# A change to a kernel

A Trainium2 kernel in raw Bass. Each change is traced through the code before it is run; then its result is given, and at the end why.

## The inputs

The reference program's inputs, by name, type and shape:

~~~text
x: float32 [128, 64, 128]
ctx_1024: float32 [128, 64, 128]
L0_xattn_wq_w: float32 [128, 128]
L0_xattn_wq_b: float32 [128]
L0_xattn_wk_w: float32 [128, 128]
L0_xattn_wk_b: float32 [128]
L0_xattn_wv_w: float32 [128, 128]
L0_xattn_wv_b: float32 [128]
L0_xattn_wc_w: float32 [128, 128]
L0_xattn_wc_b: float32 [128]
L0_ffn_norm_weight: float32 [128]
L0_ffn_router_w: float32 [8, 128]
L0_ffn_sw1: float32 [128, 512]
L0_ffn_sb1: float32 [512]
L0_ffn_sw2: float32 [512, 128]
L0_ffn_sb2: float32 [128]
L0_ffn_ew1: float32 [8, 128, 512]
L0_ffn_eb1: float32 [8, 512]
L0_ffn_ew2: float32 [8, 512, 128]
L0_ffn_eb2: float32 [8, 128]
~~~

## The kernel

This version passes the check below. Parts that the changes do not touch are left out, as marked.

~~~python
from contextlib import ExitStack
import numpy as np
# ... lines 3 to 9 stand in the diff
P = 128
D = 128
HID = 512
HC = HID // P
E = 8
TOPK = 2
HEADS, DEPTH = 16, 8
TOKENS = 128 * 64
SUB = 4
TILE = P * SUB
TILES = TOKENS // TILE
LN_EPS = 1e-5
RMS_EPS = 1e-8
COMB_EPS = 1e-6
SIG_ONE, SIG_ZERO = 16.635532, -88.0
COL_W, COL_ID, ROW = D, D + E, 140
REGION = TOKENS + TILE
PAD_ROW = E * REGION
X_ROWS = PAD_ROW + TILE
XTILES = TOPK * TOKENS // TILE + E - 1
# ... lines 30 to 36 stand in the diff
V_BQ, V_BK, V_BV, V_BC, V_NW, V_SB1, V_SB2 = 0, 1, 2, 3, 4, 5, 5 + HC
VECS = V_SB2 + 1
def constants():
    c = np.zeros((P, CONSTS), np.float32)
    i = np.arange(P)
    c[:, CM_IDENT:CM_IDENT + P] = np.eye(P)
    c[:, CM_BEFORE:CM_BEFORE + P] = i[:, None] < i[None, :]
    c[:, CM_ONES:CM_ONES + P] = 1
# ... lines 45 to 51 stand in the diff
    t[0, TB_UPTO:TB_TILE] = (np.arange(E)[None, :] <= np.arange(E)[:, None]).ravel()
    t[0, TB_TILE:TB_REG] = np.arange(XTILES)
    t[0, TB_REG:] = np.arange(E) * REGION
    return c, t
class Tile:
    def __init__(self, pair, offset):
        self.par = offset % 2
        self.half = pair + offset // 2
        self.n = 2 * pair + offset if isinstance(pair, int) else pair * 2 + offset
        self.static = isinstance(pair, int)
        self.pair, self.offset = pair, offset
    def later(self, k):
        return Tile(self.pair, self.offset + k)
    def at_least(self, k):
        return not self.static or self.n >= k
    def exists(self):
        return not self.static or 0 <= self.n < TILES
def token_kernel(nc, x, ctx_in, wq, wk, wv, wc, vecs, router, sw1, sw2, ew1, ew2, extra, consts, tables,
                 rows_dram, out):
    with ExitStack() as stack:
        def sb(name, shape, dt=F32):
            return stack.enter_context(nc.sbuf_tensor("sb_" + name, shape, dt))
        def bank(name):
            return stack.enter_context(nc.psum_tensor("ps_" + name, [P, TILE], F32))
        def sem(name):
            return stack.enter_context(nc.semaphore(name))
        def pair_of(make, name):
            return [make(f"{name}{k}") for k in range(2)]
        cst = sb("cst", [P, CONSTS])
        tab = sb("tab", [1, TABLES])
        vec = sb("vec", [P, VECS])
        w_q, w_k, w_v, w_c = (sb(n, [P, D]) for n in ("w_q", "w_k", "w_v", "w_c"))
        w_r = sb("w_r", [P, E])
        w_s1 = sb("w_s1", [P, HID])
        w_s2 = sb("w_s2", [P, HC, D])
        x_sb = [sb(f"x{k}", [P, SUB, D]) for k in range(2)]
        c_sb = [sb(f"c{k}", [P, SUB, D]) for k in range(2)]
        xn = sb("xn", [P, SUB, D])
        xnT, ctxT = sb("xnT", [P, TILE]), sb("ctxT", [P, TILE])
        k_exp, k_lin, q_exp, q_lin = (sb(n, [P, TILE]) for n in ("k_exp", "k_lin", "q_exp", "q_lin"))
# ... lines 92 to 100 stand in the diff
        pad = sb("pad", [P, SUB, ROW])
        st = [sb(f"st{k}", [P, SUB, 6]) for k in range(2)]
        mv = [sb(f"mv{k}", [P, SUB, 2]) for k in range(2)]
        spread = [sb(f"spread{k}", [P, SUB]) for k in range(2)]
        neg_mean = [sb(f"neg_mean{k}", [P, SUB]) for k in range(2)]
        rstd = [sb(f"rstd{k}", [P, SUB]) for k in range(2)]
# ... lines 107 to 121 stand in the diff
        slot = [sb(f"slot{k}", [P, TOPK, SUB], I32) for k in range(2)]
        cnt = sb("cnt", [1, E])
        tl_a, tl_n = sb("tl_a", [1, E, TILES]), sb("tl_n", [1, E])
        tl_b, tl_end = sb("tl_b", [1, E, E]), sb("tl_end", [1, E])
        tl_past, tl_used = sb("tl_past", [1, XTILES, E]), sb("tl_used", [1, XTILES, E])
        tl_e, tl_first = sb("tl_e", [1, XTILES]), sb("tl_first", [1, XTILES])
        tl_k, tl_base, tl_row = (sb(n, [1, XTILES]) for n in ("tl_k", "tl_base", "tl_row"))
        row_of, expert_of = sb("row_of", [1, XTILES], I32), sb("expert_of", [1, XTILES], I32)
        pad_at = sb("pad_at", [1, E], I32)
        DEEP = 3
        xb = [sb(f"xb{k}", [P, SUB, ROW]) for k in range(DEEP)]
        w1b = [sb(f"w1b{k}", [P, HID]) for k in range(DEEP)]
        w2b = [sb(f"w2b{k}", [P, HC, D]) for k in range(DEEP)]
        exb = [sb(f"exb{k}", [P, EXTRA]) for k in range(DEEP)]
        yb = [sb(f"yb{k}", [P, SUB, D]) for k in range(DEEP)]
        tok = [sb(f"tok{k}", [P, SUB], I32) for k in range(DEEP)]
        w_pick, w_row = sb("w_pick", [P, SUB, E]), sb("w_row", [P, SUB])
# ... lines 139 to 151 stand in the diff
        x_in, c_in = pair_of(sem, "x_in"), pair_of(sem, "c_in")
        setup = sem("setup")
        ctxT_ps, xT_ps, k_ps, v_ps, q_ps = (sem(n) for n in ("ctxT_ps", "xT_ps", "k_ps", "v_ps", "q_ps"))
        csum_ps, projT_ps, proj_ps = sem("csum_ps"), sem("projT_ps"), sem("proj_ps")
        rank_ps, nT_ps, logit_ps = sem("rank_ps"), sem("nT_ps"), sem("logit_ps")
        h_ps, yT_ps, y_ps, count_ps = sem("h_ps"), sem("yT_ps"), sem("y_ps"), sem("count_ps")
        ctxT_sb, k_parts, q_parts = sem("ctxT_sb"), sem("k_parts"), sem("q_parts")
        xn_sb, rows_sb, e_sb = sem("xn_sb"), sem("rows_sb"), sem("e_sb")
        h_sb, yT_sb, projT_sb = sem("h_sb"), sem("yT_sb"), sem("projT_sb")
        xnT_sb, kT_sb, qT_sb, nT_sb = sem("xnT_sb"), sem("kT_sb"), sem("qT_sb"), sem("nT_sb")
# ... lines 162 to 168 stand in the diff
        power = [sem("power1"), sem("power2")]
        shift_sb = [sem("shift1"), sem("shift2")]
        stored = pair_of(sem, "stored")
        scattered = pair_of(sem, "scattered")
        SCATTERS = TOPK * SUB
        table = sem("table")
        table_done = sem("table_done")
        pads_in = sem("pads_in")
        dummies_in = sem("dummies_in")
        pool_carried = sem("pool_carried")
        xb_in = [sem(f"xb_in{k}") for k in range(DEEP)]
        wb_in = [sem(f"wb_in{k}") for k in range(DEEP)]
        bxT_ps, bh_ps, byT_ps, by_ps = sem("bxT_ps"), sem("bh_ps"), sem("byT_ps"), sem("by_ps")
        bxT_sb, bh_sb, byT_sb, by_sb = sem("bxT_sb"), sem("bh_sb"), sem("byT_sb"), sem("by_sb")
        pick_sb, w_sb = sem("pick_sb"), sem("w_sb")
        added = sem("added")
# ... lines 185 to 197 left out
        def experts(engine, step):
            for u in range(DEEP):
                step(0, u)
            with engine.Fori(1, XTILES // DEEP - 1) as i:
                for u in range(DEEP):
                    step(i, u)
            for u in range(DEEP):
                step(XTILES // DEEP - 1, u)
        assert XTILES % DEEP == 0
        def carry_wait_dve():
            nc.vector.memset(carried[:, 1:2], 0.0)
# ... lines 209 to 215 left out
        def _(sp):
# ... lines 217 to 226 left out
            def store(t):
                if not t.exists():
                    return
                sp.wait_ge(out_ready, t.n + 1)
                sp.dma_start(out_t[bass.ds(t.n, 1)].rearrange("a p n -> (a p) n"),
                             out_sb[t.par][:]).then_inc(stored[t.par], 16)
            sp.dma_start(x_sb[0][:], x_t[0]).then_inc(x_in[0], 16)
            sp.dma_start(cst[:], consts).then_inc(consts_in, 16)
            sp.dma_start(c_sb[0][:], c_t[0]).then_inc(c_in[0], 16)
            sp.dma_start(vec[:], vecs).then_inc(weights_in, 16)
            for dst, src in ((w_k, wk), (w_v, wv), (w_q, wq), (w_c, wc), (w_r, router), (w_s1, sw1)):
                sp.dma_start(dst[:], src).then_inc(weights_in, 16)
            sp.dma_start(w_s2[:], sw2.rearrange("(c p) o -> p c o", p=P)).then_inc(weights_in, 16)
            sp.dma_start(tab[:], tables).then_inc(weights_in, 16)
            sp.dma_start(x_sb[1][:], x_t[1]).then_inc(x_in[1], 16)
            sp.dma_start(c_sb[1][:], c_t[1]).then_inc(c_in[1], 16)
            sp.wait_ge(setup, 1)
            sp.dma_start(rows_dram[PAD_ROW:PAD_ROW + TILE].rearrange("(p s) n -> p (s n)", s=SUB),
                         pad[:]).then_inc(pads_in, 16)
# ... lines 246 to 256 stand in the diff
                             pad[:]).then_inc(pads_in, 16)
# ... lines 258 to 278 stand in the diff
            mm, tr = nc.tensor.matmul, nc.tensor.transpose
            pe.wait_ge(consts_in, 16)
            pe.wait_ge(weights_in, 16 * 9)
            def turn(dst, src, width=D):
                for s in range(SUB):
                    last = tr(dst[:, s * P:(s + 1) * P], src(s), ident)
# ... lines 285 to 290 stand in the diff
                        pe.wait_ge(projT_sb, t.n)
                    turn(ps_ctxT, lambda s: c_sb[t.par][:, s, :]).then_inc(ctxT_ps, 1)
                    pe.wait_ge(xn_sb, t.n + 1)
# ... lines 294 to 346 stand in the diff
                turn(pb_xT, lambda s: xb[u][:, s, 0:D]).then_inc(bxT_ps, 1)
            def turn_out(i, u):
                j = i * DEEP + u
                pe.wait_ge(byT_sb, j + 1)
                if not isinstance(i, int) or j > 0:
                    pe.wait_ge(by_sb, j)
                turn(pb_y, lambda s: yT[:, s * P:(s + 1) * P]).then_inc(by_ps, 1)
            def expert_step(i, u):
                j = i * DEEP + u
# ... lines 356 to 377 left out
        def _(act):
            fn = nc.scalar.activation
            def feature(col):
                return vec[:, col:col + 1]
            def normalise(which, dst, src):
                for s in range(SUB):
                    last = fn(dst(s), src(s), ACT.Identity, bias=shift[which][:, s:s + 1],
                              scale=rstd[which][:, s:s + 1])
                return last
            def norm_x(t):
                if t.exists():
                    act.wait_ge(shift_sb[0], t.n + 1)
                    normalise(0, lambda s: xn[:, s, :], lambda s: x_sb[t.par][:, s, :]).then_inc(xn_sb, 1)
# ... lines 391 to 423 stand in the diff
                    fn(projT[:], ps_projT[:], ACT.Identity, bias=feature(V_BC)).then_inc(projT_sb, 1)
            pipeline(act, step)
            def expert_step(i, u):
                j = i * DEEP + u
                act.wait_ge(wb_in[u], 16 * 3 * (i + 1))
                for c in range(HC):
                    act.wait_ge(bh_ps, j * HC + c + 1)
                    fn(hT[:, c, :], pb_h[c][:], ACT.Relu, bias=exb[u][:, COL_B1 + c:COL_B1 + c + 1]
# ... lines 432 to 434 left out
        def _(pool):
            def scatter(t, which):
                for s in range(SUB):
                    pool.indirect_dma_start(
                        rows_dram, bass.IndirectOffsetOnAxis(ap=slot[t.par][:, which, s:s + 1], axis=0),
                        rows[t.par][:, s, :], None).then_inc(scattered[t.par], 16)
            def raise_power(which, t):
                pool.wait_ge(spread_sb[which], t.n + 1)
                nc.gpsimd.tensor_tensor(rstd[which][:], spread[which][:], minus_half[:], ALU.pow
                                        ).then_inc(power[which], 1)
                pool.wait_ge(power[which], t.n + 1)
                nc.gpsimd.tensor_tensor(shift[which][:], neg_mean[which][:], rstd[which][:], ALU.mult
                                        ).then_inc(shift_sb[which], 1)
            pool.wait_ge(setup, 1)
# ... lines 449 to 461 stand in the diff
                    scatter(v, 1)
                if t.exists():
                    raise_power(1, t)
            pipeline(pool, step)
            for k in range(2):
                pool.wait_ge(stored[k], 16 * TILES // 2)
            pool.wait_ge(dummies_in, 16)
            def expert_step(i, u):
                j = i * DEEP + u
                pool.wait_ge(by_sb, j + 1)
                if not isinstance(i, int) or j > 0:
                    pool.wait_ge(added, 16 * SUB * j)
# ... lines 474 to 480 left out
        def _(dve):
            v_ = nc.vector
            def feature(col):
                return vec[:, col:col + 1]
            class Steps:
                def __init__(self, sem, n, per):
                    self.sem, self.start, self.k = sem, n * per, 0
                def then(self, ins):
                    ins.then_inc(self.sem, 1)
                    self.k += 1
                def wait(self):
                    dve.wait_ge(self.sem, self.start + self.k)
            STAT_STEPS = 2
            def statistics(which, t, src):
                c = Steps(stat[which], t.n, STAT_STEPS)
                for s in range(SUB):
                    last = v_.bn_stats(st[which][:, s, :], src[:, s, :])
                c.then(last)
                c.wait()
                carry_wait_dve()
                for s in range(SUB):
                    last = v_.bn_aggr(mv[which][:, s, :], st[which][:, s, :])
                c.then(last)
                c.wait()
                if t.at_least(1):
                    dve.wait_ge(shift_sb[which], t.n)
                v_.tensor_scalar(neg_mean[which][:], mv[which][:, :, 0], -1.0, None, ALU.mult)
                if which == 0:
                    scale, eps = 1.0, LN_EPS
                else:
                    scale, eps = 1.0 + RMS_EPS, LN_EPS * RMS_EPS
                v_.tensor_scalar(spread[which][:], mv[which][:, :, 1], scale, eps, ALU.mult, ALU.add
                                 ).then_inc(spread_sb[which], 1)
            def stats_x(t):
                if t.exists():
                    dve.wait_ge(x_in[t.par], 16 * (t.half + 1))
                    statistics(0, t, x_sb[t.par])
# ... lines 518 to 523 stand in the diff
                v_.memset(rows[k][:, :, COL_ID + 1:ROW], 0.0)
            v_.tensor_scalar(rows[1][:, :, COL_ID], id0, float(-TILE), None, ALU.add)
            v_.tensor_scalar(pad[:, :, COL_ID], id0, float(TOKENS), None, ALU.add).then_inc(setup, 1)
            dve.wait_ge(setup, 1)
            stats_x(FIRST)
# ... lines 529 to 607 stand in the diff
                    dve.wait_ge(qkn_sb, t.n + 1)
                    dve.wait_ge(v_ps, t.n + 1)
# ... lines 610 to 656 stand in the diff
                dve.wait_ge(w_sb, j + 1)
                for s in range(SUB):
                    last = v_.tensor_scalar(yb[u][:, s, :], pb_y[:, s * P:(s + 1) * P], w_row[:, s:s + 1], None,
                                            ALU.mult)
                last.then_inc(by_sb, 1)
            def turned(i, u):
                j = i * DEEP + u
                dve.wait_ge(bxT_ps, j + 1)
                v_.tensor_scalar(xnT[:], pb_xT[:], feature(V_NW), None, ALU.mult).then_inc(bxT_sb, 1)
            def expert_step(i, u):
# ... lines 667 to 671 left out
                else:
                    finish(i - (u == 0), (u - 1) % DEEP)
                if not last_tile:
                    turned(i + (u == DEEP - 1), (u + 1) % DEEP)
                dve.wait_ge(xb_in[u], 16 * (i + 1))
                dve.wait_ge(wb_in[u], 16 * 3 * (i + 1))
                v_.tensor_tensor(w_pick[:], xb[u][:, :, COL_W:COL_W + E],
                                 exb[u][:, COL_HOT:COL_HOT + E].unsqueeze(1).to_broadcast([P, SUB, E]), ALU.mult
                                 ).then_inc(pick_sb, 1)
                v_.tensor_copy(tok[u][:], xb[u][:, :, COL_ID])
                dve.wait_ge(pick_sb, j + 1)
                if not first:
                    dve.wait_ge(by_sb, j)
                v_.tensor_reduce(w_row[:], w_pick[:], AX, ALU.add).then_inc(w_sb, 1)
                dve.wait_ge(byT_ps, j + 1)
                v_.tensor_scalar(yT[:], pb_yT[:], exb[u][:, COL_B2:COL_B2 + 1], None, ALU.add
                                 ).then_inc(byT_sb, 1)
                if last_tile:
                    finish(i, u)
            experts(dve, expert_step)
# ... lines 692 to 700 left out
    hot = np.broadcast_to(np.eye(E, dtype=np.float32)[:, None, :], (E, P, E))
    extra = np.concatenate([given(ffn + "eb1").reshape(E, HC, P).transpose(0, 2, 1),
                            given(ffn + "eb2")[:, :, None], hot], axis=2)
# ... lines 704 to 717 left out
    rows_dram = nc.dram_tensor("rows_dram", (X_ROWS, ROW), F32, kind="Internal").ap()
# ... lines 719 to 722 left out
~~~

## The check

Each version is built for the chip and then run in the instruction-level simulator with its race detector on. The run must end, and the outputs must be finite and agree with the reference within bounds. A version can fail by a data race, a semaphore race, a deadlock, NaN or inf, wrong values, a read of memory that it has not written, or a refusal by the build. The simulator fills memory that was never written with NaN and refuses most reads of bytes that still belong to an earlier tile. The race detector takes semaphore waits and drains, with what follows from them, as order. Queue order serves between TensorE's matmuls and transposes, except in the row-tile case below; on another engine it does not order a compute instruction's write after an earlier compute instruction's read, whatever the distance. It also counts as data races, when nothing orders them, two engines on one PSUM bank and 32-partition quadrant, reads included; two matmuls from different row tiles of one tiling mode into one bank and quadrant; and two Pool instructions in which different Q7 cores both read or both write the same 16 partitions, the cores being counted from each operand's start partition. A wait on an engine's compute instruction covers its earlier compute instructions. Most reads of SBUF or PSUM bytes last written under another tensor's name are refused, padding included.

## Change 1, to the kernel above

~~~diff
--- before.py
+++ after.py
@@ -3,7 +3,9 @@
 import concourse.bass as bass
 from concourse import mybir
 F32 = mybir.dt.float32
+BF16 = mybir.dt.bfloat16
 I32 = mybir.dt.int32
+U32 = mybir.dt.uint32
 ALU = mybir.AluOpType
 ACT = mybir.ActivationFunctionType
 AX = mybir.AxisListType.X
@@ -30,7 +32,7 @@
 OUT_ROWS = TOKENS + TILE
 COL_B1, COL_B2, COL_HOT, EXTRA = 0, HC, HC + 1, HC + 1 + E
 CM_IDENT, CM_BEFORE, CM_ONES, CM_HEADS = 0, P, 2 * P, 3 * P
-CS_BASE, CS_ORDER, CS_ID = 4 * P, 4 * P + SUB * E, 4 * P + 2 * SUB * E
+CS_BASE, CS_EXPERT, CS_ID = 4 * P, 4 * P + SUB * E, 4 * P + SUB * E + E
 CONSTS = CS_ID + SUB
 TB_STEP, TB_UPTO, TB_TILE, TB_REG = 0, E * TILES, E * TILES + E * E, E * TILES + E * E + XTILES
 TABLES = TB_REG + E
@@ -45,7 +47,7 @@
     same_place = i[:, None] % DEPTH == i[None, :] % DEPTH
     c[:, CM_HEADS:CM_HEADS + P] = same_place & (i[:, None] // DEPTH <= i[None, :] // DEPTH)
     c[:, CS_BASE:CS_BASE + SUB * E] = np.tile(np.arange(E) * REGION, SUB)
-    c[:, CS_ORDER:CS_ORDER + SUB * E] = np.tile(E - np.arange(E), SUB)
+    c[:, CS_EXPERT:CS_EXPERT + E] = np.arange(E)
     c[:, CS_ID:CS_ID + SUB] = np.arange(TILE).reshape(P, SUB)
     t = np.zeros((1, TABLES), np.float32)
     t[0, TB_STEP:TB_UPTO] = np.tile(np.arange(TILES) * TILE, E)
@@ -92,9 +94,9 @@
         kT, qT = sb("kT", [P, TILE]), sb("qT", [P, TILE])
         k_inv, qk, qkn, attnT = (sb(n, [P, TILE]) for n in ("k_inv", "qk", "qkn", "attnT"))
         projT = sb("projT", [P, TILE])
-        x2 = sb("x2", [P, SUB, D])
+        x2 = [sb(f"x2_{k}", [P, SUB, D]) for k in range(2)]
         rows = [sb(f"rows{k}", [P, SUB, ROW]) for k in range(2)]
-        nT = sb("nT", [P, TILE])
+        nT = [sb(f"nT{k}", [P, TILE]) for k in range(2)]
         hT = sb("hT", [P, HC, TILE])
         yT = sb("yT", [P, TILE])
         out_sb = [sb(f"out{k}", [P, SUB, D]) for k in range(2)]
@@ -107,15 +109,15 @@
         shift = [sb(f"shift{k}", [P, SUB]) for k in range(2)]
         carried = sb("carried", [P, 2])
         minus_half = sb("minus_half", [P, SUB])
-        key, key2, e_neg, den, prob = (sb(n, [P, SUB, E]) for n in ("key", "key2", "e_neg", "den", "prob"))
-        best = sb("best", [P, SUB])
-        hit = sb("hit", [P, SUB, E])
-        ranked = sb("ranked", [P, SUB, E])
+        key, e_neg, den, prob = (sb(n, [P, SUB, E]) for n in ("key", "e_neg", "den", "prob"))
+        sorted_key, sorted_at = sb("sorted_key", [P, SUB, E]), sb("sorted_at", [P, SUB, E], U32)
+        top_at = sb("top_at", [P, SUB, TOPK])
         hot = sb("hot", [P, TOPK, SUB, E])
-        chosen = sb("chosen", [P, SUB, E])
-        score = sb("score", [P, SUB, E])
+        chosen = sb("chosen", [P, SUB, E], BF16)
+        tile_count, seen = sb("tile_count", [P, E]), sb("seen", [P, E], BF16)
+        before_b, ones_b = sb("before_b", [P, P], BF16), sb("ones_b", [P, P], BF16)
+        score = sb("score", [P, SUB, E + 1])
         total, inv_total = sb("total", [P, SUB]), sb("inv_total", [P, SUB])
-        seen = sb("seen", [P, SUB + 1, E])
         place = sb("place", [P, SUB, E])
         placed = sb("placed", [P, TOPK, SUB, E])
         slot_f = sb("slot_f", [P, TOPK, SUB])
@@ -139,13 +141,12 @@
         b = [bank(f"b{k}") for k in range(8)]
         ps_ctxT, ps_xT, ps_k, ps_v, ps_q, ps_csum = b[0], b[1], b[2], b[3], b[4], b[6]
         ps_projT, ps_proj, ps_nT, ps_yT, ps_y = b[0], b[1], b[5], b[4], b[5]
-        ps_h = [b[0], b[1], b[5], b[2]]
+        ps_h = [b[5], b[0], b[1], b[2]]
         ps_logit, ps_rank, ps_count = b[7][:, 0:SUB * E], b[7][:, 64:64 + SUB * E], b[7][:, 128:128 + E]
         pb_xT, pb_h, pb_yT, pb_y = b[0], b[1:5], b[5], b[6]
-        ident, before = cst[:, CM_IDENT:CM_IDENT + P], cst[:, CM_BEFORE:CM_BEFORE + P]
-        ones, heads = cst[:, CM_ONES:CM_ONES + P], cst[:, CM_HEADS:CM_HEADS + P]
+        ident, heads = cst[:, CM_IDENT:CM_IDENT + P], cst[:, CM_HEADS:CM_HEADS + P]
         base = cst[:, CS_BASE:CS_BASE + SUB * E].rearrange("p (s e) -> p s e", s=SUB)
-        order = cst[:, CS_ORDER:CS_ORDER + SUB * E].rearrange("p (s e) -> p s e", s=SUB)
+        expert_no = cst[:, CS_EXPERT:CS_EXPERT + E]
         id0 = cst[:, CS_ID:CS_ID + SUB]
         consts_in = sem("consts_in")
         weights_in = sem("weights_in")
@@ -162,7 +163,7 @@
         inv_sb, qk_sb, qkn_sb, attn_sb = sem("inv_sb"), sem("qk_sb"), sem("qkn_sb"), sem("attn_sb")
         place_sb, placed_sb, slot_f_sb, slot_sb = (sem(n) for n in ("place_sb", "placed_sb", "slot_f_sb", "slot_sb"))
         key_sb, routed, out_ready, x2_sb = sem("key_sb"), sem("routed"), sem("out_ready"), sem("x2_sb")
-        inv_total_sb = sem("inv_total_sb")
+        counted, seen_sb = sem("counted"), sem("seen_sb")
         route = sem("route")
         stat = [sem("stat1"), sem("stat2")]
         spread_sb = [sem("spread1"), sem("spread2")]
@@ -246,11 +247,30 @@
             sp.dma_start(out[TOKENS:OUT_ROWS].rearrange("(p s) n -> p s n", s=SUB),
                          pad[:, :, 0:D]).then_inc(dummies_in, 16)
             def step(t):
-                store(t.later(-1))
+                store(t.later(-2))
                 if t.exists():
                     load(t.later(2))
             pipeline(sp, step)
+            def load_rows(i, u):
+                row = sp.value_load(row_of[0:1, bass.ds(i * DEEP + u, 1)], min_val=0, max_val=PAD_ROW)
+                sp.dma_start(xb[u][:], rows_dram[bass.ds(row, TILE)].rearrange("(p s) n -> p (s n)", s=SUB)
+                             ).then_inc(xb_in[u], 16)
+            def load_weights(i, u):
+                e = sp.value_load(expert_of[0:1, bass.ds(i * DEEP + u, 1)], min_val=0, max_val=E - 1)
+                if not isinstance(i, int) or i > 0:
+                    sp.wait_ge(byT_sb, (i - 1) * DEEP + u + 1)
+                sp.dma_start(w1b[u][:], ew1[bass.ds(e, 1)].rearrange("a p n -> (a p) n")
+                             ).then_inc(wb_in[u], 16)
+                sp.dma_start(w2b[u][:], ew2[bass.ds(e, 1)].rearrange("a (c p) n -> p (a c) n", p=P)
+                             ).then_inc(wb_in[u], 16)
+                sp.dma_start(exb[u][:], extra[bass.ds(e, 1)].rearrange("a p n -> (a p) n")
+                             ).then_inc(wb_in[u], 16)
+            def expert_load(i, u):
+                load_weights(i, u)
+                load_rows(i, u)
             sp.wait_ge(table_done, 1)
+            for u in range(DEEP):
+                load_weights(0, u)
             for e in range(E):
                 at = sp.value_load(pad_at[0:1, e:e + 1], min_val=e * REGION, max_val=e * REGION + TOKENS)
                 sp.dma_start(rows_dram[bass.ds(at, TILE)].rearrange("(p s) n -> p (s n)", s=SUB),
@@ -258,21 +278,11 @@
             sp.wait_ge(pads_in, 16 * (E + 1))
             for k in range(2):
                 sp.wait_ge(scattered[k], SCAT_ALL)
-            def expert_load(i, u):
-                j = i * DEEP + u
-                row = sp.value_load(row_of[0:1, bass.ds(j, 1)], min_val=0, max_val=PAD_ROW)
-                e = sp.value_load(expert_of[0:1, bass.ds(j, 1)], min_val=0, max_val=E - 1)
-                if not isinstance(i, int) or i > 0:
-                    sp.wait_ge(added, 16 * SUB * (j - DEEP + 1))
-                sp.dma_start(xb[u][:], rows_dram[bass.ds(row, TILE)].rearrange("(p s) n -> p (s n)", s=SUB)
-                             ).then_inc(xb_in[u], 16)
-                sp.dma_start(w1b[u][:], ew1[bass.ds(e, 1)].rearrange("a p n -> (a p) n")
-                             ).then_inc(wb_in[u], 16)
-                sp.dma_start(w2b[u][:], ew2[bass.ds(e, 1)].rearrange("a (c p) n -> p (a c) n", p=P)
-                             ).then_inc(wb_in[u], 16)
-                sp.dma_start(exb[u][:], extra[bass.ds(e, 1)].rearrange("a p n -> (a p) n")
-                             ).then_inc(wb_in[u], 16)
-            experts(sp, expert_load)
+            for u in range(DEEP):
+                load_rows(0, u)
+            with sp.Fori(1, XTILES // DEEP) as i:
+                for u in range(DEEP):
+                    expert_load(i, u)
             sp.wait_ge(added, 16 * SUB * XTILES)
         @block.tensor
         def _(pe):
@@ -285,6 +295,29 @@
                 return last
             def step(t):
                 u, v = t.later(-1), t.later(-2)
+                has_u, has_v = u.exists(), v.exists()
+                def hidden(c):
+                    mm(ps_h[c][:], w_s1[:, c * P:(c + 1) * P], nT[v.par][:], start=True, stop=True
+                       ).then_inc(h_ps, 1)
+                if has_v:
+                    pe.wait_ge(routed, v.n + 1)
+                    every = chosen[:].rearrange("p s e -> p (s e)")
+                    by_sub = ps_rank.rearrange("p (s e) -> p s e", s=SUB)
+                    mm(ps_rank, before_b[:], every, start=True, stop=False)
+                    for s in range(SUB - 1):
+                        mm(by_sub[:, s + 1:SUB, :], ones_b[:],
+                           chosen[:, s:s + 1, :].to_broadcast([P, SUB - 1 - s, E]),
+                           start=False, stop=False, skip_group_check=True)
+                    if v.at_least(1):
+                        pe.wait_ge(seen_sb, v.n)
+                    mm(by_sub, ones_b[:], seen[:].unsqueeze(1).to_broadcast([P, SUB, E]),
+                       start=False, stop=True).then_inc(rank_ps, 1)
+                if not t.exists() and not has_u and has_v:
+                    mm(ps_count, ones_b[:], seen[:], start=True, stop=False, skip_group_check=True)
+                    for s in range(SUB):
+                        last = mm(ps_count, ones_b[:], chosen[:, s, :], start=False, stop=(s == SUB - 1),
+                                  skip_group_check=True)
+                    last.then_inc(count_ps, 1)
                 if t.exists():
                     pe.wait_ge(c_in[t.par], 16 * (t.half + 1))
                     if t.at_least(1):
@@ -294,53 +327,55 @@
                     if t.at_least(1):
                         pe.wait_ge(x2_sb, t.n)
                     turn(ps_xT, lambda s: xn[:, s, :]).then_inc(xT_ps, 1)
+                if has_v:
+                    pe.wait_ge(nT_sb, v.n + 1)
+                    if v.at_least(1):
+                        pe.wait_ge(out_ready, v.n)
+                    hidden(0)
+                if t.exists():
                     pe.wait_ge(ctxT_sb, t.n + 1)
                     mm(ps_k[:], w_k[:], ctxT[:], start=True, stop=True).then_inc(k_ps, 1)
-                    mm(ps_v[:], w_v[:], ctxT[:], start=True, stop=True).then_inc(v_ps, 1)
                     pe.wait_ge(xnT_sb, t.n + 1)
                     mm(ps_q[:], w_q[:], xnT[:], start=True, stop=True).then_inc(q_ps, 1)
-                if v.exists() and v.at_least(0):
-                    pe.wait_ge(routed, v.n + 1)
-                    mm(ps_rank, before, chosen[:].rearrange("p s e -> p (s e)"), start=True, stop=False)
-                    mm(ps_rank, ones, seen[:, 0:SUB, :].rearrange("p s e -> p (s e)"), start=False,
-                       stop=True).then_inc(rank_ps, 1)
-                if u.exists() and u.at_least(0):
-                    pe.wait_ge(rows_sb, u.n + 1)
-                    if u.at_least(1):
-                        pe.wait_ge(out_ready, u.n)
-                    turn(ps_nT, lambda s: rows[u.par][:, s, 0:D]).then_inc(nT_ps, 1)
-                if t.exists():
+                    mm(ps_v[:], w_v[:], ctxT[:], start=True, stop=True).then_inc(v_ps, 1)
                     pe.wait_ge(kT_sb, t.n + 1)
                     mm(ps_csum[:], heads, kT[:], start=True, stop=True).then_inc(csum_ps, 1)
-                if u.exists() and u.at_least(0):
+                if has_v:
+                    hidden(1)
+                    hidden(2)
+                    pe.wait_ge(h_sb, v.n * HC + 1)
+                if has_u:
+                    pe.wait_ge(rows_sb, u.n + 1)
+                    turn(ps_nT, lambda s: rows[u.par][:, s, 0:D]).then_inc(nT_ps, 1)
+                if has_v:
+                    if t.exists():
+                        pe.wait_ge(k_parts, t.n + 1)
+                    hidden(3)
+                if has_u:
                     pe.wait_ge(nT_sb, u.n + 1)
                     if u.at_least(1):
                         pe.wait_ge(place_sb, u.n)
                     for s in range(SUB):
-                        last = mm(ps_logit[:, s * E:(s + 1) * E], nT[:, s * P:(s + 1) * P], w_r[:],
+                        last = mm(ps_logit[:, s * E:(s + 1) * E], nT[u.par][:, s * P:(s + 1) * P], w_r[:],
                                   start=True, stop=True)
                     last.then_inc(logit_ps, 1)
-                    for c in range(HC):
-                        mm(ps_h[c][:], w_s1[:, c * P:(c + 1) * P], nT[:], start=True, stop=True
-                           ).then_inc(h_ps, 1)
+                if has_v:
                     if t.exists():
                         pe.wait_ge(q_parts, t.n + 1)
                     for c in range(HC):
-                        pe.wait_ge(h_sb, u.n * HC + c + 1)
+                        pe.wait_ge(h_sb, v.n * HC + c + 1)
                         last = mm(ps_yT[:], w_s2[:, c, :], hT[:, c, :], start=(c == 0), stop=(c == HC - 1))
                     last.then_inc(yT_ps, 1)
                 if t.exists():
                     pe.wait_ge(attn_sb, t.n + 1)
                     mm(ps_projT[:], w_c[:], attnT[:], start=True, stop=True).then_inc(projT_ps, 1)
-                if u.exists() and u.at_least(0):
-                    pe.wait_ge(yT_sb, u.n + 1)
+                if has_v:
+                    pe.wait_ge(yT_sb, v.n + 1)
                     turn(ps_y, lambda s: yT[:, s * P:(s + 1) * P]).then_inc(y_ps, 1)
                 if t.exists():
                     pe.wait_ge(projT_sb, t.n + 1)
                     turn(ps_proj, lambda s: projT[:, s * P:(s + 1) * P]).then_inc(proj_ps, 1)
             pipeline(pe, step)
-            pe.wait_ge(place_sb, TILES)
-            mm(ps_count, ones, seen[:, SUB, :], start=True, stop=True).then_inc(count_ps, 1)
             def turn_in(i, u):
                 j = i * DEEP + u
                 pe.wait_ge(xb_in[u], 16 * (i + 1))
@@ -391,33 +426,45 @@
             act.wait_ge(weights_in, 16 * 9)
             norm_x(FIRST)
             def step(t):
-                u = t.later(-1)
-                has_u = u.exists() and u.at_least(0)
+                u, v = t.later(-1), t.later(-2)
+                has_u, has_v = u.exists(), v.exists()
+                def hidden(c):
+                    act.wait_ge(h_ps, v.n * HC + c + 1)
+                    fn(hT[:, c, :], ps_h[c][:], ACT.Relu, bias=feature(V_SB1 + c)).then_inc(h_sb, 1)
                 if t.exists():
                     act.wait_ge(ctxT_ps, t.n + 1)
                     fn(ctxT[:], ps_ctxT[:], ACT.Copy).then_inc(ctxT_sb, 1)
+                    act.wait_ge(xT_ps, t.n + 1)
+                    fn(xnT[:], ps_xT[:], ACT.Copy).then_inc(xnT_sb, 1)
+                if has_v:
+                    hidden(0)
+                if t.exists():
                     act.wait_ge(k_ps, t.n + 1)
                     fn(k_exp[:], ps_k[:], ACT.Exp, bias=feature(V_BK))
                     fn(k_lin[:], ps_k[:], ACT.Relu, bias=feature(V_BK)).then_inc(k_parts, 1)
+                    act.wait_ge(q_ps, t.n + 1)
+                    fn(q_exp[:], ps_q[:], ACT.Exp, bias=feature(V_BQ))
+                    fn(q_lin[:], ps_q[:], ACT.Relu, bias=feature(V_BQ)).then_inc(q_parts, 1)
                 if has_u:
                     act.wait_ge(shift_sb[1], u.n + 1)
                     if u.at_least(2):
                         act.wait_ge(scattered[u.par], 16 * SCATTERS * u.half)
-                    normalise(1, lambda s: rows[u.par][:, s, 0:D], lambda s: x2[:, s, :]).then_inc(rows_sb, 1)
-                if t.exists():
-                    act.wait_ge(q_ps, t.n + 1)
-                    fn(q_exp[:], ps_q[:], ACT.Exp, bias=feature(V_BQ))
-                    fn(q_lin[:], ps_q[:], ACT.Relu, bias=feature(V_BQ)).then_inc(q_parts, 1)
+                    normalise(1, lambda s: rows[u.par][:, s, 0:D], lambda s: x2[u.par][:, s, :]
+                              ).then_inc(rows_sb, 1)
+                if has_v:
+                    hidden(1)
+                    hidden(2)
                 if has_u:
-                    for c in range(HC):
-                        act.wait_ge(h_ps, u.n * HC + c + 1)
-                        fn(hT[:, c, :], ps_h[c][:], ACT.Relu, bias=feature(V_SB1 + c)).then_inc(h_sb, 1)
-                        if c == 0:
-                            act.wait_ge(key_sb, u.n + 1)
-                            fn(e_neg[:], key[:], ACT.Exp, scale=-1.0).then_inc(e_sb, 1)
+                    act.wait_ge(nT_ps, u.n + 1)
+                    fn(nT[u.par][:], ps_nT[:], ACT.Identity, scale=feature(V_NW)).then_inc(nT_sb, 1)
+                if has_v:
+                    hidden(3)
+                if has_u:
+                    act.wait_ge(key_sb, u.n + 1)
+                    fn(e_neg[:], key[:], ACT.Exp, scale=-1.0).then_inc(e_sb, 1)
                 norm_x(t.later(1))
-                if has_u:
-                    act.wait_ge(yT_ps, u.n + 1)
+                if has_v:
+                    act.wait_ge(yT_ps, v.n + 1)
                     fn(yT[:], ps_yT[:], ACT.Identity, bias=feature(V_SB2)).then_inc(yT_sb, 1)
                 if t.exists():
                     act.wait_ge(projT_ps, t.n + 1)
@@ -449,13 +496,17 @@
             raise_power(0, FIRST)
             def step(t):
                 v = t.later(-2)
-                has_v = v.exists() and v.at_least(0)
+                has_v = v.exists()
                 if has_v:
                     pool.wait_ge(slot_sb, v.n + 1)
                     pool.wait_ge(routed, v.n + 1)
                     pool.wait_ge(rows_sb, v.n + 1)
                     carry_wait_pool(v.n)
                     scatter(v, 0)
+                if t.exists():
+                    pool.wait_ge(qT_sb, t.n + 1)
+                    pool.wait_ge(kT_sb, t.n + 1)
+                    nc.gpsimd.tensor_tensor(qk[:], qT[:], kT[:], ALU.mult).then_inc(qk_sb, 1)
                 if t.later(1).exists():
                     raise_power(0, t.later(1))
                 if has_v:
@@ -518,6 +569,9 @@
             dve.wait_ge(consts_in, 16)
             v_.memset(minus_half[:], -0.5)
             v_.memset(seen[:], 0.0)
+            v_.memset(score[:, :, E:E + 1], COMB_EPS)
+            v_.tensor_copy(before_b[:], cst[:, CM_BEFORE:CM_BEFORE + P])
+            v_.tensor_copy(ones_b[:], cst[:, CM_ONES:CM_ONES + P])
             v_.memset(pad[:, :, 0:COL_ID], 0.0)
             v_.memset(pad[:, :, COL_ID + 1:ROW], 0.0)
             for k in range(2):
@@ -529,79 +583,90 @@
             dve.wait_ge(weights_in, 16 * 9)
             def over_experts(ap):
                 return ap.unsqueeze(2).to_broadcast([P, SUB, E])
-            ROUTE_STEPS = 22
+            ROUTE_STEPS = 10
             def route_tile(u):
-                c = Steps(route, u.n, ROUTE_STEPS)
-                def do(ins):
-                    c.then(ins)
-                    c.wait()
-                for which, keys in ((0, key), (1, key2)):
-                    do(v_.tensor_reduce(best[:], keys[:], AX, ALU.max))
-                    do(v_.tensor_tensor(hit[:], keys[:], over_experts(best[:]), ALU.is_equal))
-                    do(v_.tensor_tensor(ranked[:], hit[:], order, ALU.mult))
-                    do(v_.tensor_reduce(best[:], ranked[:], AX, ALU.max))
-                    do(v_.tensor_tensor(hot[:, which], ranked[:], over_experts(best[:]), ALU.is_equal))
-                    if which == 0:
-                        do(v_.scalar_tensor_tensor(key2[:], hot[:, 0], -1e30, key[:], ALU.mult, ALU.add))
-                do(v_.tensor_tensor(chosen[:], hot[:, 0], hot[:, 1], ALU.add))
-                do(v_.tensor_copy(seen[:, 0, :], seen[:, SUB, :]))
-                for s in range(SUB):
-                    do(v_.tensor_tensor(seen[:, s + 1, :], seen[:, s, :], chosen[:, s, :], ALU.add))
+                start = u.n * ROUTE_STEPS
+                def done(ins):
+                    ins.then_inc(route, 1)
+                def wait(k):
+                    dve.wait_ge(route, start + k)
+                dve.wait_ge(key_sb, u.n + 1)
+                carry_wait_dve()
+                for s in range(SUB):
+                    last = v_.max(sorted_key[:, s, :], key[:, s, :])
+                done(last)
+                wait(1)
+                carry_wait_dve()
+                for s in range(SUB):
+                    last = v_.max_index(sorted_at[:, s, :], sorted_key[:, s, :], key[:, s, :])
+                done(last)
                 dve.wait_ge(e_sb, u.n + 1)
-                do(v_.tensor_scalar(den[:], e_neg[:], 1.0, None, ALU.add))
-                do(v_.reciprocal(prob[:], den[:]))
-                do(v_.tensor_tensor(score[:], prob[:], chosen[:], ALU.mult))
-                do(v_.tensor_reduce(total[:], score[:], AX, ALU.add))
-                do(v_.tensor_scalar(inv_total[:], total[:], COMB_EPS, None, ALU.add))
-                assert c.k == ROUTE_STEPS, c.k
-                v_.reciprocal(total[:], inv_total[:]).then_inc(inv_total_sb, 1)
-                dve.wait_ge(inv_total_sb, u.n + 1)
+                done(v_.tensor_scalar(den[:], e_neg[:], 1.0, None, ALU.add))
+                wait(2)
+                done(v_.tensor_copy(top_at[:], sorted_at[:, :, 0:TOPK]))
+                wait(3)
+                done(v_.reciprocal(prob[:], den[:]))
+                wait(4)
+                four = [P, SUB, TOPK, E]
+                done(v_.tensor_tensor(hot[:].rearrange("p i s e -> p s i e"),
+                                      top_at[:].unsqueeze(3).to_broadcast(four),
+                                      expert_no.unsqueeze(1).unsqueeze(1).to_broadcast(four), ALU.is_equal))
+                wait(6)
+                if u.at_least(1):
+                    dve.wait_ge(rank_ps, u.n)
+                done(v_.tensor_tensor(chosen[:], hot[:, 0], hot[:, 1], ALU.add))
+                wait(7)
+                done(v_.tensor_tensor(score[:, :, 0:E], prob[:], chosen[:], ALU.mult))
+                wait(8)
+                done(v_.tensor_reduce(total[:], score[:], AX, ALU.add))
+                wait(9)
+                done(v_.reciprocal(inv_total[:], total[:]))
+                wait(10)
                 if u.at_least(2):
                     dve.wait_ge(scattered[u.par], 16 * SCATTERS * u.half)
-                v_.tensor_tensor(rows[u.par][:, :, COL_W:COL_W + E], score[:], over_experts(total[:]), ALU.mult)
+                v_.tensor_tensor(rows[u.par][:, :, COL_W:COL_W + E], score[:, :, 0:E],
+                                 inv_total[:].unsqueeze(2).to_broadcast([P, SUB, E]), ALU.mult)
                 v_.tensor_scalar(rows[u.par][:, :, COL_ID], rows[1 - u.par][:, :, COL_ID], float(TILE), None,
                                  ALU.add).then_inc(routed, 1)
+            def count_tile(v):
+                v_.tensor_reduce(tile_count[:], chosen[:].rearrange("p s e -> p e s"), AX, ALU.add
+                                 ).then_inc(counted, 1)
             def step(t):
                 u, v = t.later(-1), t.later(-2)
-                has_u, has_v = u.exists() and u.at_least(0), v.exists() and v.at_least(0)
-                if t.exists():
-                    dve.wait_ge(xT_ps, t.n + 1)
-                    v_.tensor_copy(xnT[:], ps_xT[:]).then_inc(xnT_sb, 1)
-                    dve.wait_ge(k_parts, t.n + 1)
-                    v_.scalar_tensor_tensor(kT[:], k_exp[:], 1.0, k_lin[:], ALU.min, ALU.add
-                                            ).then_inc(kT_sb, 1)
+                has_u, has_v = u.exists(), v.exists()
                 if has_v:
                     dve.wait_ge(rank_ps, v.n + 1)
                     dve.wait_ge(routed, v.n + 1)
                     v_.tensor_tensor(place[:], ps_rank.rearrange("p (s e) -> p s e", s=SUB), base, ALU.add
                                      ).then_inc(place_sb, 1)
+                    count_tile(v)
                     dve.wait_ge(place_sb, v.n + 1)
-                    for i in range(TOPK):
-                        last = v_.tensor_tensor(placed[:, i], hot[:, i], place[:], ALU.mult)
-                    last.then_inc(placed_sb, 1)
+                    v_.tensor_tensor(placed[:], hot[:], place[:].unsqueeze(1).to_broadcast([P, TOPK, SUB, E]),
+                                     ALU.mult).then_inc(placed_sb, 1)
+                    dve.wait_ge(counted, v.n + 1)
+                    v_.tensor_tensor(seen[:], seen[:], tile_count[:], ALU.add).then_inc(seen_sb, 1)
                     dve.wait_ge(placed_sb, v.n + 1)
+                    v_.tensor_reduce(slot_f[:], placed[:], AX, ALU.add).then_inc(slot_f_sb, 1)
+                    dve.wait_ge(slot_f_sb, v.n + 1)
                     if v.at_least(2):
                         dve.wait_ge(scattered[v.par], 16 * SCATTERS * v.half)
-                    v_.tensor_reduce(slot_f[:], placed[:], AX, ALU.add).then_inc(slot_f_sb, 1)
-                    dve.wait_ge(slot_f_sb, v.n + 1)
                     v_.tensor_copy(slot[v.par][:], slot_f[:]).then_inc(slot_sb, 1)
-                if has_u:
-                    dve.wait_ge(nT_ps, u.n + 1)
-                    v_.tensor_scalar(nT[:], ps_nT[:], feature(V_NW), None, ALU.mult).then_inc(nT_sb, 1)
+                if t.exists():
+                    dve.wait_ge(k_parts, t.n + 1)
+                    v_.scalar_tensor_tensor(kT[:], k_exp[:], 1.0, k_lin[:], ALU.min, ALU.add
+                                            ).then_inc(kT_sb, 1)
+                stats_x(t.later(1))
                 if t.exists():
                     dve.wait_ge(q_parts, t.n + 1)
                     v_.scalar_tensor_tensor(qT[:], q_exp[:], 1.0, q_lin[:], ALU.min, ALU.add
                                             ).then_inc(qT_sb, 1)
+                    dve.wait_ge(csum_ps, t.n + 1)
+                    v_.reciprocal(k_inv[:], ps_csum[:]).then_inc(inv_sb, 1)
                 if has_u:
                     dve.wait_ge(logit_ps, u.n + 1)
                     v_.tensor_scalar(key[:], ps_logit.rearrange("p (s e) -> p s e", s=SUB), SIG_ONE, SIG_ZERO,
                                      ALU.min, ALU.max).then_inc(key_sb, 1)
-                stats_x(t.later(1))
-                if t.exists():
-                    dve.wait_ge(csum_ps, t.n + 1)
-                    v_.reciprocal(k_inv[:], ps_csum[:]).then_inc(inv_sb, 1)
-                    dve.wait_ge(qT_sb, t.n + 1)
-                    v_.tensor_tensor(qk[:], qT[:], kT[:], ALU.mult).then_inc(qk_sb, 1)
+                if t.exists():
                     dve.wait_ge(inv_sb, t.n + 1)
                     dve.wait_ge(qk_sb, t.n + 1)
                     v_.tensor_tensor(qkn[:], qk[:], k_inv[:], ALU.mult).then_inc(qkn_sb, 1)
@@ -610,47 +675,50 @@
                     v_.scalar_tensor_tensor(attnT[:], ps_v[:], feature(V_BV), qkn[:], ALU.add, ALU.mult
                                             ).then_inc(attn_sb, 1)
                 if has_u:
-                    dve.wait_ge(key_sb, u.n + 1)
                     route_tile(u)
-                    dve.wait_ge(y_ps, u.n + 1)
-                    if u.at_least(2):
-                        dve.wait_ge(stored[u.par], 16 * u.half)
-                    v_.tensor_tensor(out_sb[u.par][:].rearrange("p s d -> p (s d)"), ps_y[:],
-                                     x2[:].rearrange("p s d -> p (s d)"), ALU.add).then_inc(out_ready, 1)
+                if has_v:
+                    dve.wait_ge(y_ps, v.n + 1)
+                    if v.at_least(2):
+                        dve.wait_ge(stored[v.par], 16 * v.half)
+                    v_.tensor_tensor(out_sb[v.par][:].rearrange("p s d -> p (s d)"), ps_y[:],
+                                     x2[v.par][:].rearrange("p s d -> p (s d)"), ALU.add).then_inc(out_ready, 1)
                 if t.exists():
                     dve.wait_ge(proj_ps, t.n + 1)
-                    if has_u:
-                        dve.wait_ge(out_ready, u.n + 1)
-                    v_.tensor_tensor(x2[:].rearrange("p s d -> p (s d)"), ps_proj[:],
+                    if has_v:
+                        dve.wait_ge(out_ready, v.n + 1)
+                    v_.tensor_tensor(x2[t.par][:].rearrange("p s d -> p (s d)"), ps_proj[:],
                                      x_sb[t.par][:].rearrange("p s d -> p (s d)"), ALU.add).then_inc(x2_sb, 1)
                     dve.wait_ge(x2_sb, t.n + 1)
-                    statistics(1, t, x2)
+                    statistics(1, t, x2[t.par])
+                if not t.exists() and not has_u and has_v:
+                    make_table()
+            def make_table():
+                c = Steps(table, 0, 0)
+                def do(ins):
+                    c.then(ins)
+                    c.wait()
+                step_t = tab[:, TB_STEP:TB_UPTO].rearrange("a (e m) -> a e m", e=E)
+                upto_t = tab[:, TB_UPTO:TB_TILE].rearrange("a (e m) -> a e m", e=E)
+                tile_t, reg_t = tab[:, TB_TILE:TB_REG], tab[:, TB_REG:TB_REG + E]
+                dve.wait_ge(count_ps, 1)
+                do(v_.tensor_copy(cnt[:], ps_count[0:1, :]))
+                v_.tensor_tensor(pad_at[:], cnt[:], reg_t, ALU.add)
+                do(v_.tensor_tensor(tl_a[:], cnt[:].unsqueeze(2).to_broadcast([1, E, TILES]), step_t, ALU.is_gt))
+                do(v_.tensor_reduce(tl_n[:], tl_a[:], AX, ALU.add))
+                do(v_.tensor_tensor(tl_b[:], tl_n[:].unsqueeze(1).to_broadcast([1, E, E]), upto_t, ALU.mult))
+                do(v_.tensor_reduce(tl_end[:], tl_b[:], AX, ALU.add))
+                many = [1, XTILES, E]
+                do(v_.tensor_tensor(tl_past[:], tile_t.unsqueeze(2).to_broadcast(many),
+                                    tl_end[:].unsqueeze(1).to_broadcast(many), ALU.is_ge))
+                do(v_.tensor_reduce(tl_e[:], tl_past[:], AX, ALU.add))
+                do(v_.tensor_tensor(tl_used[:], tl_past[:], tl_n[:].unsqueeze(1).to_broadcast(many), ALU.mult))
+                do(v_.tensor_reduce(tl_first[:], tl_used[:], AX, ALU.add))
+                do(v_.tensor_tensor(tl_k[:], tile_t, tl_first[:], ALU.subtract))
+                do(v_.tensor_scalar(tl_base[:], tl_e[:], float(REGION), None, ALU.mult))
+                do(v_.scalar_tensor_tensor(tl_row[:], tl_k[:], float(TILE), tl_base[:], ALU.mult, ALU.add))
+                do(v_.tensor_scalar(expert_of[:], tl_e[:], float(E - 1), None, ALU.min))
+                v_.tensor_scalar(row_of[:], tl_row[:], float(PAD_ROW), None, ALU.min).then_inc(table_done, 1)
             pipeline(dve, step)
-            c = Steps(table, 0, 0)
-            def do(ins):
-                c.then(ins)
-                c.wait()
-            step_t = tab[:, TB_STEP:TB_UPTO].rearrange("a (e m) -> a e m", e=E)
-            upto_t = tab[:, TB_UPTO:TB_TILE].rearrange("a (e m) -> a e m", e=E)
-            tile_t, reg_t = tab[:, TB_TILE:TB_REG], tab[:, TB_REG:TB_REG + E]
-            dve.wait_ge(count_ps, 1)
-            do(v_.tensor_copy(cnt[:], ps_count[0:1, :]))
-            v_.tensor_tensor(pad_at[:], cnt[:], reg_t, ALU.add)
-            do(v_.tensor_tensor(tl_a[:], cnt[:].unsqueeze(2).to_broadcast([1, E, TILES]), step_t, ALU.is_gt))
-            do(v_.tensor_reduce(tl_n[:], tl_a[:], AX, ALU.add))
-            do(v_.tensor_tensor(tl_b[:], tl_n[:].unsqueeze(1).to_broadcast([1, E, E]), upto_t, ALU.mult))
-            do(v_.tensor_reduce(tl_end[:], tl_b[:], AX, ALU.add))
-            many = [1, XTILES, E]
-            do(v_.tensor_tensor(tl_past[:], tile_t.unsqueeze(2).to_broadcast(many),
-                                tl_end[:].unsqueeze(1).to_broadcast(many), ALU.is_ge))
-            do(v_.tensor_reduce(tl_e[:], tl_past[:], AX, ALU.add))
-            do(v_.tensor_tensor(tl_used[:], tl_past[:], tl_n[:].unsqueeze(1).to_broadcast(many), ALU.mult))
-            do(v_.tensor_reduce(tl_first[:], tl_used[:], AX, ALU.add))
-            do(v_.tensor_tensor(tl_k[:], tile_t, tl_first[:], ALU.subtract))
-            do(v_.tensor_scalar(tl_base[:], tl_e[:], float(REGION), None, ALU.mult))
-            do(v_.scalar_tensor_tensor(tl_row[:], tl_k[:], float(TILE), tl_base[:], ALU.mult, ALU.add))
-            do(v_.tensor_scalar(expert_of[:], tl_e[:], float(E - 1), None, ALU.min))
-            v_.tensor_scalar(row_of[:], tl_row[:], float(PAD_ROW), None, ALU.min).then_inc(table_done, 1)
             def finish(i, u):
                 j = i * DEEP + u
                 dve.wait_ge(by_ps, j + 1)
~~~

### Trace

1. Inventory, in diff order.
- Names: BF16, U32; `CS_ORDER` becomes `CS_EXPERT`.
- Buffers: `x2` and `nT` become pairs; `chosen`, `seen`, `before_b`, `ones_b` are bf16; `sorted_key`, `sorted_at`, `top_at`, `tile_count` are new; `score` gains a column.
- PSUM: `ps_h` becomes `[b[5], b[0], b[1], b[2]]`; logit, rank and count stay in `b[7]`.
- Semaphores: `counted` and `seen_sb` replace `inv_total_sb`.
- SP: `store(t.later(-2))`; expert loads split, with the wait on `added` replaced by one on `byT_sb`.
- PE: rank first in a step, the shared expert moved from u to v, the count moved into the last step.
- ACT: takes the xnT and nT evacuations. Pool: takes `qk`. DVE: new routing, `count_tile`, `make_table` inside `step`.

2. Constants and setup. `CS_ID = 4*P + SUB*E + E` leaves E columns for `CS_EXPERT`, filled with 0..7. `before_b` and `ones_b` are copied from `cst` after `dve.wait_ge(consts_in, 16)`. `seen` is memset, and `score[:, :, E:E+1]` is set to COMB_EPS. PE first reads these after `pe.wait_ge(routed, 1)`, an increment that DVE issues later and that covers the setup. Nothing unwritten is read here. bf16 counts are exact: `seen` reaches at most 4 per tile over 16 tiles, 64.

3. Middle trip, shared PSUM banks. Is `b[5]` safe under hidden 0, nT and y? PE waits `out_ready >= v.n` (the previous y was read) before hidden 0, `h_sb >= v.n*HC+1` before the nT turn, and `nT_sb >= u.n+1` before the y turn. `b[0]`: ctxT was read by `ctxT_sb`, then hidden 1; projT comes after all four `h_sb` waits. `b[1]`: xT was read by `xnT_sb`, then hidden 2, then proj. `b[2]`: `k_parts` precedes hidden 3. `b[4]`: `q_parts` precedes yT. The reuses listed here are ordered by those waits.

4. Can the steady step deadlock? PE order is rank, ctxT, xT, hidden 0, k, q, v, csum, hidden 1 and 2, nT, hidden 3, logit, yT, proj, y. ACT order is ctxT, xnT, hidden 0, k, q, rows, hidden 1 and 2, nT, hidden 3, e_neg. csum needs `kT_sb`, which DVE gives after `k_parts`; ACT reaches that after hidden 0, which PE issues before k. Pool's `qk` needs qT and kT, both made before DVE waits on `qk_sb`. DVE's key needs the logits, which need ACT's nT. No cycle appears in the printed waits.

5. Rank arithmetic. The first matmul clears the bits and writes all 32 columns; `ones_b` matmuls for s = 0, 1, 2 add to the later subtiles; the last adds `seen` to all four. This equals the old prefix. `max` over eight values plus `max_index` gives the two best, and `is_equal` against 0..7 gives the hot masks. `chosen` for u is rewritten only after `rank_ps >= u.n`, so rank has read the older tile. Those values look right.

6. Bank 7 in a middle trip. DVE reads `ps_rank` into `place`; PE's next write there is logit, behind `pe.wait_ge(place_sb, u.n)`, with u.n = v.n+1, so the read of v is finished. That spot is guarded.

7. Bank 7 in the last trip. TILES = 8192/512 = 16. At t = 17, u = 16 does not exist and v = 15 does. PE issues the rank group with `.then_inc(rank_ps, 1)`, bringing it to 16, and goes straight into
`mm(ps_count, ones_b[:], seen[:], start=True, ...)` followed by four more. What stands between the two? Nothing: the old `pe.wait_ge(place_sb, TILES)` was deleted along with its block. DVE meanwhile passes `dve.wait_ge(rank_ps, 16)` and runs `v_.tensor_tensor(place[:], ps_rank..., base, ALU.add)`, reading `b[7]` on all four quadrants. Columns 64..95 and 128..135 differ, but both lie in one 2 KiB bank. The Trainium skill's PSUM page says two engines on one bank and quadrant collide even at disjoint columns, and that they must be guarded by bank. PE's count writes and DVE's place read have no order either way.

8. `seen` in the same trip. DVE issues `v_.tensor_tensor(seen[:], seen[:], tile_count[:], ALU.add)` after waiting only on `rank_ps`, `place_sb` and `counted`. The first count matmul reads `seen` as its moving operand after rank. `rank_ps` marks the matmul before it, so the DVE write may land before, during or after that read. If it lands first, tile 15 is counted twice, since the count also adds `chosen`. No `count_ps` wait occurs before it; that wait sits later in `make_table`. This is a second unordered pair, on SBUF.

9. Expert loads. `load_weights` waits `byT_sb >= (i-1)*DEEP+u+1`; for i=1, u=0 that is 1. By then DVE has read `xb[0]` for w_pick and tok, since they precede byT on its queue and the wait covers them; PE's transpose and matmuls and ACT's biases come before byT through `byT_ps`. So `xb`, `w1b`, `w2b` and `exb` may be refilled.

10. What else did the deleted wait on `added` protect? Pool's scatter-adds for tile j-3 use `tok[u]` and `yb[u]` (their lines are left out, but `added` counts SUB of them per tile). For tile 3, DVE writes `tok[0]` after `xb_in[0] >= 32`, and later `yb[0]` in `finish` behind `by_ps` and `w_sb`. Formerly `xb_in` implied `added >= 64`. Now no printed wait on DVE leads back to `added`; SP waits on it only at the end. Lines 667 to 671 are unseen, so this one rests on what is printed: another likely unordered write against the DMA reads.

11. Weighing. The bank-7 overlap at the last pipeline step comes first in program time and is certain by absence of order, whatever the schedule; the `seen` pair follows at the same step, and the expert `tok`/`yb` reuse later. Wrong counts could result but would come after the detector's finding. No deadlock or build refusal was found. The forecast is a data race, first met between PE's count matmuls and DVE's work on the last tile.

Verdict before the run: it fails with a data race (chance of passing: 4 in 100).

### Result

The version failed with a data race.

~~~text
PsumBankConflict: PSUM bank conflict (core 0): DVE READ(ps_b1) and the earlier PE WRITE(ps_b1) both use PSUM bank 1, partitions 0-31, and nothing orders them: the earlier instruction is PE instruction #638 and engine DVE is only synchronized with PE instructions through #630.
Prior Instruction I-1019 :  PE Matmult out=[dt.float32@ps_b1_set:[[512, 128], [1, 512]]] in=[dt.float32@sb_nT0_set:[[512, 128], [1, 512]], dt.float32@sb_w_s1_set+256:[[512, 128], [1, 128]]] start_tensor_calc=True stop_tensor_calc=True tile_size=(128, 128) tile_position=(0, 0)  update:S[h_ps]++1
Current Instruction I-3129 : DVE TensorTensor wait:S[out_ready]>=14 out=[dt.float32@sb_x2_1_set:[[512, 128], [1, 512]]] in=[dt.float32@ps_b1_set:[[512, 128], [1, 512]], dt.float32@sb_x1_set:[[512, 128], [1, 512]]] op=AluOpType.add  update:S[x2_sb]++1
~~~

## Trying a fix

The message sets DVE's read of `ps_b1` for `x2_sb`, waiting `out_ready>=14` (v = 13, t = 15), against PE #638, a matmul from `nT0` into `ps_b1`; DVE is ordered only through PE #630. The PE write is `hidden(2)` for v = 14 at t = 16, set off by `ps_h = [b[5], b[0], b[1], b[2]]` with the shared expert moved to v. In steady steps `pe.wait_ge(x2_sb, t.n)` before the xT turn guards bank 1; at t = 16 `t.exists()` is false, so it vanishes, while `hidden(0)` needs only `out_ready>=14`. Step 3 checked middle trips only. A repair can supply `x2_sb>=16` before `hidden(2)`; `u.n + 1` gives that, and repeats `t.n` earlier. The same slip, a dropped wait, stands in steps 7, 8 and 10: the count can wait for `seen_sb>=16`, and `tok`/`yb` reuse needs `added`.

~~~diff
--- before.py
+++ after.py
@@ -314,9 +314,6 @@
                        start=False, stop=True).then_inc(rank_ps, 1)
                 if not t.exists() and not has_u and has_v:
-                    mm(ps_count, ones_b[:], seen[:], start=True, stop=False, skip_group_check=True)
-                    for s in range(SUB):
-                        last = mm(ps_count, ones_b[:], chosen[:, s, :], start=False, stop=(s == SUB - 1),
-                                  skip_group_check=True)
-                    last.then_inc(count_ps, 1)
+                    pe.wait_ge(seen_sb, v.n + 1)
+                    mm(ps_count, ones_b[:], seen[:], start=True, stop=True).then_inc(count_ps, 1)
                 if t.exists():
                     pe.wait_ge(c_in[t.par], 16 * (t.half + 1))
@@ -343,4 +340,6 @@
                 if has_v:
                     hidden(1)
+                    if has_u:
+                        pe.wait_ge(x2_sb, u.n + 1)
                     hidden(2)
                     pe.wait_ge(h_sb, v.n * HC + 1)
@@ -747,4 +746,6 @@
                                  exb[u][:, COL_HOT:COL_HOT + E].unsqueeze(1).to_broadcast([P, SUB, E]), ALU.mult
                                  ).then_inc(pick_sb, 1)
+                if not isinstance(i, int) or i > 0:
+                    dve.wait_ge(added, 16 * SUB * (j - DEEP + 1))
                 v_.tensor_copy(tok[u][:], xb[u][:, :, COL_ID])
                 dve.wait_ge(pick_sb, j + 1)
~~~

At t = 16 PE now waits for the last `proj` read. `seen_sb>=16` also covers the earlier `place` read, and `seen` then holds all sixteen tiles, so adding `chosen` would double count. DVE's `added` wait covers tile j-3 before `tok` and `yb` are rewritten; Pool's own wait orders later increments after those counted. None of the new waits needs later work of its own engine, so deadlock looks unlikely. The left-out loads and expert lines are the main risk. Chance of passing: 82 in 100.

The patched version passed the check.

The run confirms the three waits and the shortened count together; no hunk was run alone, nor was the patched version run on a chip. The patch cures the fault. "`hidden(0)` needs only `out_ready>=14`" is false: `routed>=15`, `seen_sb>=14` and `nT_sb>=15` stand before it too, yet none implies the read. Given up is the count's overlap with DVE's last `place` and `seen` work. The `x2_sb` wait could also stand before `hidden(1)`. The `added` wait rests partly on left-out lines.

## Why change 1 failed

The deciding rule, from the Trainium skill's PSUM page, is that two engines on one bank and quadrant need an order. In the older kernel the hidden matmuls worked on u, behind `pe.wait_ge(nT_sb, u.n + 1)`, which follows from x2 of that tile. A run on a chip could go wrong: the page reports a collision error and wrong reads, and `hidden(2)` may also overwrite data still to be read.

The trace in hindsight. The forecast was right, but it rested on another pair than the one reported: steps 7 and 11 decided it on `b[7]`, while the message names `b[1]` one trip earlier. Step 11 is false in "first met between PE's count matmuls and DVE's work on the last tile", and for the same reason in its claim that the bank-7 overlap "comes first in program time". Step 3 checked banks for a middle trip only and left trip 16 untested. Step 4's PE order is off at its end: the code has yT, projT, y and then the `ps_proj` turn. Step 8's "waiting only on `rank_ps`, `place_sb` and `counted`" leaves out `routed`, which does not order the pair.

The pairs in steps 7 and 8 follow from the code but were not run to a report. The patched version has neither: its count follows `seen_sb >= 16`, and so DVE's `place` read and `seen` write. Step 10's doubt is likely right and rested partly on left-out lines; the patched version adds the wait on `added`.

To carry over. When pipeline work moves to a later stage and shares PSUM banks, walk each drain trip where one stage's block is skipped, and check that a wait inside that block was not the bank's only guard against the previous trip's reader.
